# A change to a kernel

A Trainium2 kernel in raw Bass. Each change is traced through the code before it is run; then its result is given, and at the end why.

## The inputs

The reference program's inputs, by name, type and shape:

~~~text
L0_attn_a_x: float32 [8, 256, 128]
L0_attn_a_Wq: float32 [128, 128]
L0_attn_a_Wk: float32 [128, 128]
L0_attn_a_Wv: float32 [128, 128]
L0_attn_a_Wo: float32 [128, 128]
L0_attn_b_w_qkv: float32 [128, 3072]
L0_attn_b_w_out: float32 [1024, 128]
L0_ffn_gate_w: float32 [8, 128]
L0_ffn_gate_b: float32 [8]
L0_ffn_w1: float32 [8, 256, 128]
L0_ffn_b1: float32 [8, 256]
L0_ffn_w3: float32 [8, 256, 128]
L0_ffn_b3: float32 [8, 256]
L0_ffn_w2: float32 [8, 128, 128]
L0_ffn_b2: float32 [8, 128]
L0_ffn_sw1: float32 [256, 128]
L0_ffn_sb1: float32 [256]
L0_ffn_sw3: float32 [256, 128]
L0_ffn_sb3: float32 [256]
L0_ffn_sw2: float32 [128, 128]
L0_ffn_sb2: float32 [128]
L1_attn_a_W_Q: float32 [128, 128]
L1_attn_a_W_K: float32 [128, 128]
L1_attn_a_W_V: float32 [128, 128]
L1_attn_a_W_O: float32 [128, 128]
L1_attn_b_W_up: float32 [128, 256]
L1_attn_b_b_up: float32 [256]
L1_attn_b_conv_w: float32 [128, 3]
L1_attn_b_conv_b: float32 [128]
L1_attn_b_W_delta: float32 [128, 128]
L1_attn_b_b_delta: float32 [128]
L1_attn_b_W_B: float32 [128, 64]
L1_attn_b_b_B: float32 [64]
L1_attn_b_W_C: float32 [128, 64]
L1_attn_b_b_C: float32 [64]
L1_attn_b_A_log: float32 [128, 64]
L1_attn_b_D_skip: float32 [128]
L1_attn_b_W_down: float32 [128, 128]
L1_attn_b_b_down: float32 [128]
L1_ffn_gate_w: float32 [32, 128]
L1_ffn_w_gate_up: float32 [32, 128, 128]
L1_ffn_w_down: float32 [32, 64, 128]
L1_ffn_shared_w_gate_up: float32 [128, 128]
L1_ffn_shared_w_down: float32 [64, 128]
~~~

## The kernel

This version passes the check below. Parts that the changes do not touch are left out, as marked.

~~~python
from contextlib import ExitStack
import concourse.bass as bass
from concourse import mybir
LAYERS = 8
PASSES = 4
ALU = mybir.AluOpType
ACT = mybir.ActivationFunctionType
AX_X = mybir.AxisListType.X
F32 = mybir.dt.float32
BF16 = mybir.dt.bfloat16
F32R = mybir.dt.float32r
P = 128
T = 512
NT = T // P
L = 256
NB = T // L
H = 16
DA = 8
DB = 64
E0, K0 = 8, 2
E1, K1 = 32, 4
# ... lines 22 to 27 left out
    for name, width in parts:
# ... lines 29 to 50 left out
def up_tables():
    return [layout([(f"{w}{e}", P) for e in range(E0 + 1) for w in ("w1g", "w3g", "w1l", "w3l")]),
            layout([(f"{w}{p}", P) for p in range(E1 // 2) for w in ("g", "u")])]
class Core:
    def __init__(self, nc, ctx, const_in, half_in, weights_in, up_in):
        self.nc, self.ctx = nc, ctx
        self.const_in, self.half_in, self.weights_in, self.up_in = const_in, half_in, weights_in, up_in
        self.const_at, self.half_at, self.group_at = tables()
        sb = self.sb
        self.const = sb("const", [P, self.const_at[1]])
        self.half = sb("half", [P, self.half_at[1]], BF16)
        self.weights = {g: sb(f"weights{g}", [P, self.group_at[g][1]]) for g in (3, 4, 5)}
        self.up_at = up_tables()
        self.up_high, self.up_low, self.up_whole = {}, {}, {}
# ... lines 65 to 69 left out
        self.base = sb("base", [P, 2, E1])
        self.banks = ctx.enter_context(nc.psum_tensor("banks", [P, 8, 512], F32))
        self.bank = [self.banks[:, i, :] for i in range(8)]
        self.tokens = [ctx.enter_context(nc.semaphore(f"tokens{p}")) for p in range(PASSES)]
        self.half_loaded = ctx.enter_context(nc.semaphore("half_loaded"))
        self.loaded_first = ctx.enter_context(nc.semaphore("loaded_first"))
        self.loaded = ctx.enter_context(nc.semaphore("loaded"))
        self.w_loaded = [ctx.enter_context(nc.semaphore(f"w_loaded{g}")) for g in range(6)]
        self.up_loaded = [ctx.enter_context(nc.semaphore(f"up_loaded{n}")) for n in range(2)]
# ... lines 79 to 82 left out
    def sb(self, name, shape, dt=F32):
        return self.ctx.enter_context(self.nc.sbuf_tensor(name, shape, dt, side="left"))
    def hold_weights(self, ctx, groups):
        for g in groups:
            self.weights[g] = ctx.enter_context(
                self.nc.sbuf_tensor(f"weights{g}", [P, self.group_at[g][1]], F32, side="left"))
    def hold_up(self, ctx, n):
# ... lines 90 to 95 stand in the diff
    def room(self, number):
        home, side = ExitStack(), ("right", "left")[number % 2]
        def sb(name, shape, dt=F32):
            return home.enter_context(self.nc.sbuf_tensor(f"{name}_{number}", shape, dt, side=side))
        return home, sb
    def table(self, act, name):
        if self.table_set != name:
            act.preload_act_table_set(name)
            self.table_set = name
    def load_tables(self, sp):
        rest = self.const_at[0]["cosq"][0]
        sp.dma_start(self.weights[0][:], self.weights_in[0]).then_inc(self.w_loaded[0], 16)
        sp.dma_start(self.const[:, rest:], self.const_in[:, rest:]).then_inc(self.loaded, 16)
        sp.dma_start(self.up_whole[0][:], self.up_in[0]).then_inc(self.up_loaded[0], 16)
        sp.dma_start(self.half[:], self.half_in).then_inc(self.half_loaded, 16)
        for g in range(1, 6):
            sp.dma_start(self.weights[g][:], self.weights_in[g]).then_inc(self.w_loaded[g], 16)
    def c(self, name):
        at, width = self.const_at[0][name]
        return self.const[:, at:at + width]
    def h(self, name):
        at, width = self.half_at[0][name]
        return self.half[:, at:at + width]
    def w(self, g, name):
        at, width = self.group_at[g][0][name]
        return self.weights[g][:, at:at + width]
    def up_parts(self, n, name):
        at, width = self.up_at[n][0][name]
        return self.up_high[n][:, at:at + width], self.up_low[n][:, at:at + width]
    def semaphores(self, layer, names):
        self.generations.pop(0).close()
        self.generations.append(self.ctx.enter_context(ExitStack()))
        self.opened += 1
        return {n: self.generations[-1].enter_context(self.nc.semaphore(f"{layer}{self.opened}_{n}")) for n in names}
# ... lines 130 to 146 left out
        def link(ins):
            self.count += 1
            ins.then_inc(self.sem, 1)
            engine.wait_ge(self.sem, self.count)
        return link
class Following:
    def __init__(self, piece, engine, nxt, host):
        self.piece, self.engine, self.done = piece, engine, 0
        self.count = nxt.pieces if nxt else 0
        self.upto = nxt.within[host] if nxt else []
    def slot(self, n):
        while self.done < self.count and self.done < self.upto[n]:
            self.piece(self.engine, 0, self.done)
            self.done += 1
    def rest(self):
# ... lines 162 to 171 left out
def keep_clock(k, pe, n, bank=5):
    for _ in range(n):
        pe.matmul(k.bank[bank][:], k.h("identb"), k.half[:, 0:512], start=True, stop=True)
def turn_in(k, x_in, nxt):
# ... lines 176 to 178 left out
    with ExitStack() as ctx:
        tok = ctx.enter_context(nc.sbuf_tensor("tok_in", [P, PASSES, NT, P], F32, side="left"))
        block = ctx.enter_context(nc.Block(no_gpsimd_drain=True))
# ... lines 182 to 226 left out
def turn_out(k, x_out):
    nc = k.nc
    s = k.semaphores("turn_out", ["turned", "copied", "stored"])
    with ExitStack() as ctx:
        tok = ctx.enter_context(nc.sbuf_tensor("tok_out", [P, PASSES, NT, P], F32, side="left"))
        block = ctx.enter_context(nc.Block(no_gpsimd_drain=True))
# ... lines 233 to 255 left out
PREP = ["n_cent", "n_sq", "n_copy", "n_var", "n_ln", "n_rstd", "n_out", "x_high", "x_low"]
# ... lines 257 to 263 left out
def prepare_scalar(k, act, s, p, n):
    if n == 0:
# ... lines 266 to 269 left out
        act.activation(k.xc[:], k.bank[7][:], ACT.Copy).then_inc(s["n_copy"], 1)
    if n == 1:
        act.wait_ge(s["n_var"], p + 1)
        k.table(act, "natural_log_exp_and_others")
        act.activation(k.sq[:], k.bank[7][:], ACT.Ln, bias=k.c("eps")).then_inc(s["n_ln"], 1)
        act.wait_ge(s["n_ln"], p + 1)
        act.activation(k.sq[:], k.sq[:], ACT.Exp, scale=-0.5).then_inc(s["n_rstd"], 1)
def prepare_gpsimd(k, pool, s, p):
    pool.wait_ge(s["n_rstd"], p + 1)
    pool.tensor_tensor(k.xn[:, p % 2, :], k.xc[:], k.sq[:], ALU.mult).then_inc(s["n_out"], 1)
def cut_scalar(k, act, s, p, x_high):
    act.wait_ge(s["n_out"], p + 1)
    act.activation(x_high[:, p % 2, :], k.xn[:, p % 2, :], ACT.Copy).then_inc(s["x_high"], 1)
# ... lines 283 to 286 left out
ROUTE = ["logits", "r_diff", "r_exp", "r_mask", "r_count", "r_split", "r_turned", "r_rows"]
# ... lines 288 to 302 left out
def route_turn(k, pe, s, p, split):
    pe.wait_ge(s["r_split"], p + 1)
    rows = split.shape[2]
# ... lines 306 to 312 left out
def route_vector(k, dve, s, link, buf, p, n, experts, choices, bias, seg, cap):
    E = experts
# ... lines 315 to 319 left out
    cw = buf["cw"][:, :, 0:E]
    W = buf["cw"].shape[2]
# ... lines 322 to 361 left out
        link(dve.tensor_copy(part(0), buf["cw"][:]))
        link(dve.tensor_tensor(buf["rest"][:], buf["cw"][:], part(0), ALU.subtract))
        link(dve.tensor_copy(part(1), buf["rest"][:]))
        link(dve.tensor_tensor(buf["rest"][:], buf["rest"][:], part(1), ALU.subtract))
        dve.tensor_copy(part(2), buf["rest"][:]).then_inc(s["r_split"], 1)
    if n == 5:
        dve.wait_ge(s["r_turned"], p + 1)
        rows = 3 * W
        dve.tensor_copy(buf["rows"][0:rows, p % 2, :], k.bank[7][:].bitcast(BF16)[0:rows, 0:T]) \
# ... lines 371 to 376 left out
    buf["cw"], buf["rest"] = sb("r_cw", [P, NT, width]), sb("r_rest", [P, NT, width])
    buf["split"] = sb("r_split", [P, NT, 3 * width], BF16)
    buf["rows"] = sb("r_rows", [P, 2, T], BF16)
# ... lines 380 to 382 left out
def linear_attention(k, number):
    nc = k.nc
    G, N = 0, DA
    ALL = PASSES * N
    width, step = k.up_at[0][1], 4 * P
    cuts = [slice(at, at + step) for at in range(0, width, step)]
# ... lines 389 to 391 left out
    links = Chain(s["links"])
    home, sb = k.room(number)
    q, qn, kk = sb("lin_q", [P, T]), sb("lin_qn", [P, 2, T]), sb("lin_k", [P, 2, T])
    q_low, k_low = sb("lin_q_low", [P, T]), sb("lin_k_low", [P, T])
    ksum, prod, inv = sb("lin_ksum", [P, T]), sb("lin_prod", [P, T]), sb("lin_inv", [P, T])
# ... lines 397 to 421 left out
        link = links.on(act)
# ... lines 423 to 437 left out
    def gpsimd(pool, p, n):
        if n == 1:
            prepare_gpsimd(k, pool, s, p)
        if n == 4:
            pool.wait_ge(s["ksum"], p + 1)
            pool.tensor_tensor(prod[:], ksum[:], q[:], ALU.mult).then_inc(s["prod"], 1)
        if n == 6:
            pool.wait_ge(s["inv"], p + 1)
            pool.tensor_tensor(qn[:, p % 2, :], q[:], inv[:], ALU.mult).then_inc(s["qn"], 1)
# ... lines 447 to 473 left out
    def programs(nxt, block, kv, state, weighted):
# ... lines 475 to 521 left out
        def _(pool):
            follow = Following(nxt.gpsimd, pool, nxt, "lin")
            for g in range(ALL):
# ... lines 525 to 536 left out
                if e in (2, 5, 7) and p < 3:
                    i = 3 * p + (2, 5, 7).index(e)
                    pool.wait_ge(s["up_high"], i + 1)
                    pool.tensor_tensor(k.up_low[0][:, cuts[i]], k.up_whole[0][:, cuts[i]],
                                       k.up_high[0][:, cuts[i]].bitcast(F32), ALU.subtract).then_inc(s["up_low"], 1)
            follow.rest()
        @block.vector
        def _(dve):
            follow = Following(nxt.vector, dve, nxt, "lin")
            def residual(p):
                dve.wait_ge(s["y"], N * (p + 1))
                dve.tensor_tensor(k.x[:, p, :], k.x[:, p, :], k.bank[6][:], ALU.add).then_inc(s["done"], 1)
            for g in range(ALL):
                p, e = g // N, g % N
                dve.wait_ge(s["v"], g + 1)
                dve.tensor_tensor(kv[:, g % 2, :], k.bank[g % 2][:], kk[:, p % 2, :], ALU.mult).then_inc(s["kv"], 1)
# ... lines 553 to 566 left out
def biased_ffn(k, number):
    nc = k.nc
    G, N, W = 1, E0 + 1, E0 + 1
    CW = (4, 6)
    ALL = PASSES * N
    s = k.semaphores("ffn0", ["dve", "h", "cw", "h1", "h3", "gate", "linear", "tanh", "act", "down",
                              "cw_turned", "cw_rows", "summed", "done"] + PREP + ROUTE)
    w = lambda name: k.w(G, name)
    links = Chain(s["dve"])
    home, sb = k.room(number)
# ... lines 577 to 579 left out
    def tensor(pe, p, n):
        if n == 0:
            if p == 0:
                pe.wait_ge(k.loaded, 16)
                pe.wait_ge(k.half_loaded, 16)
                pe.wait_ge(k.w_loaded[G], 16)
# ... lines 586 to 599 left out
    def scalar(act, p, n):
# ... lines 601 to 608 left out
        if n == 8:
            act.wait_ge(s["cw_turned"], p + 1)
            act.activation(cwr[0:W, p % 2, :], k.bank[7][0:W, :], ACT.Copy).then_inc(s["cw_rows"], 1)
    def gpsimd(pool, p, n):
        if n == 2:
            prepare_gpsimd(k, pool, s, p)
    def vector(dve, p, n):
        link = links.on(dve)
        if n == 0 and p == 0:
            dve.wait_ge(k.w_loaded[G], 16)
# ... lines 619 to 626 left out
    def run(nxt):
        s1 = [sb(f"ffn0_s1{c}", [P, 2, T]) for c in "gl"]
        hg, hl = sb("ffn0_hg", [P, 2, T]), sb("ffn0_hl", [P, 2, T])
        th = sb("ffn0_th", [P, 2, T])
        p1 = sb("ffn0_p1", [P, T])
# ... lines 632 to 634 left out
    def programs(nxt, block, s1, hg, hl, th, p1, a):
# ... lines 636 to 639 left out
        def _(pe):
# ... lines 641 to 657 left out
            def spread_weights(g):
# ... lines 659 to 663 left out
                pe.matmul(k.bank[CW[g % 2]][:], k.h("sel0")[0:3 * W, e * P:(e + 1) * P], buf["rows"][0:3 * W, p % 2, :],
                          start=True, stop=True).then_inc(s["cw"], 1)
            def down(g):
                p, e = g // N, g % N
                pe.wait_ge(s["act"], g + 1)
                if e == 0 and p >= 1:
                    pe.wait_ge(s["done"], p)
                pe.matmul(k.bank[5][:], w(f"w2{e}"), a[:, g % 2, :], start=(e == 0), stop=False) \
                    .then_inc(s["down"], 1)
                if e == N - 1:
                    pe.wait_ge(s["cw_rows"], p + 1)
                    pe.matmul(k.bank[5][:], w("b2")[0:W, :], cwr[0:W, p % 2, :], start=False, stop=True) \
                        .then_inc(s["summed"], 1)
# ... lines 677 to 690 left out
        def _(act):
            follow = Following(nxt.scalar, act, nxt, "ffn0")
            act.wait_ge(k.w_loaded[G], 16)
            k.table(act, "exp_and_others")
            def first(g, c):
# ... lines 696 to 699 left out
                act.activation(s1[c][:, g % 2, :], k.bank[2 * c][:], ACT.Identity,
                               bias=w("b1" + "gl"[c])[:, e:e + 1]).then_inc(s["h1"], 1)
            first(0, 0)
            first(0, 1)
            for g in range(ALL):
# ... lines 705 to 707 left out
                act.wait_ge(s["gate"], g + 1)
                if g >= 2:
                    act.wait_ge(s["act"], g - 1)
                act.activation(th[:, g % 2, :], hg[:, g % 2, :], ACT.Tanh, scale=ALPHA / 2).then_inc(s["tanh"], 1)
# ... lines 712 to 719 left out
        def _(pool):
            follow = Following(nxt.gpsimd, pool, nxt, "ffn0")
            for g in range(ALL):
                pool.wait_ge(s["h3"], 2 * g + 1)
                pool.tensor_scalar(hg[:, g % 2, :], hg[:, g % 2, :], LIMIT, -BIG, ALU.min, ALU.max) \
                    .then_inc(s["gate"], 1)
# ... lines 726 to 734 left out
        def _(dve):
            link = links.on(dve)
            follow = Following(nxt.vector, dve, nxt, "ffn0")
            def hidden(g):
                e = g % N
                for c, h in enumerate((hg, hl)):
                    dve.wait_ge(s["h1"], 2 * g + c + 1)
                    dve.wait_ge(s["h"], 4 * g + 2 * c + 2)
                    dve.scalar_tensor_tensor(h[:, g % 2, :], k.bank[2 * c + 1][:], w("b3" + "gl"[c])[:, e:e + 1],
                                             s1[c][:, g % 2, :], ALU.add, ALU.mult).then_inc(s["h3"], 1)
            def residual(p):
                dve.wait_ge(s["summed"], p + 1)
                dve.tensor_tensor(k.x[:, p, :], k.x[:, p, :], k.bank[5][:], ALU.add).then_inc(s["done"], 1)
            hidden(0)
            hidden(1)
            for g in range(ALL):
                dve.wait_ge(s["tanh"], g + 1)
                link(dve.scalar_tensor_tensor(p1[:], th[:, g % 2, :], 1.0, hg[:, g % 2, :], ALU.add, ALU.mult))
                dve.wait_ge(s["linear"], g + 1)
                link(dve.scalar_tensor_tensor(p1[:], hl[:, g % 2, :], 1.0, p1[:], ALU.add, ALU.mult))
                if g + 2 < ALL:
                    hidden(g + 2)
                dve.wait_ge(s["cw"], g + 1)
                if g >= 2:
                    dve.wait_ge(s["down"], g - 1)
                dve.tensor_tensor(a[:, g % 2, :], p1[:], k.bank[CW[g % 2]][:], ALU.mult).then_inc(s["act"], 1)
                dve.wait_ge(s["act"], g + 1)
                if g >= N and g % N == 0:
                    residual(g // N - 1)
                if g // N + 1 < PASSES:
                    vector(dve, g // N + 1, g % N)
                else:
                    follow.slot(g % N)
            residual(PASSES - 1)
            follow.rest()
    return Stage(s, home, N, {"lin": (1, 2, 3, 4, 5, 6, 7, 9), "wide": (0,) * 7 + (1, 3, 3, 3, 4, 4, 5, 7, 8)},
                 tensor, scalar, gpsimd, vector, run, prepared)
def rotary_attention(k, number):
    nc = k.nc
    G = 3
    NS = 4 * 2 * NB
    ALL = PASSES * NS
    RING, DEEP = 3, 3
# ... lines 778 to 784 stand in the diff
    table = lambda name: spread(k.c(name), [P, NB, L], 1)
    two = lambda ap: ap.rearrange("p (b t) -> p b t", b=NB)
    home, sb = k.room(number)
    vm = sb("rot_v_by_head", [P, 2, NT, H, 4 * DA])
    q, kk, km = sb("rot_q", [P, 2, T]), sb("rot_k", [P, T]), sb("rot_km", [P, 2, 4, T])
    t1, t2 = sb("rot_t1", [P, T]), sb("rot_t2", [P, T])
    def tensor(pe, p, n):
        if n == 6:
            if p == 0:
                pe.wait_ge(k.loaded, 16)
                pe.wait_ge(k.w_loaded[G], 16)
            if p >= 1:
                pe.wait_ge(s["vm"], p)
            if p >= 2:
                pe.wait_ge(s["done"], p - 1)
# ... lines 800 to 829 left out
    def gpsimd(pool, p, n):
        if n == 5 and p == 0:
            pool.memset(vm[:], 0.0).then_inc(s["cleared"], 1)
        if n == 8:
            prepare_gpsimd(k, pool, s, p)
        if n == 10:
            pool.wait_ge(s["roped"], 4 * p + 2)
            pool.tensor_tensor(q[:, p % 2, :], t1[:], t2[:], ALU.add).then_inc(s["q"], 1)
        if n == 12:
            pool.wait_ge(s["roped"], 4 * p + 4)
            pool.tensor_tensor(kk[:], t1[:], t2[:], ALU.add).then_inc(s["k"], 1)
            pool.wait_ge(s["k"], p + 1)
            for c in range(4):
                pool.tensor_scalar(km[:, p % 2, c, :], kk[:], k.c("rows")[:, c:c + 1], 1.0, ALU.mult, ALU.mult) \
                    .then_inc(s["km"], 1)
    def vector(dve, p, n):
        if 9 <= n < 13:
# ... lines 847 to 852 left out
            dve.tensor_tensor(two((t1, t2)[c % 2][:]), two(k.bank[7]), table(("cosq", "sinq", "cosk", "sink")[c]),
                              ALU.mult).then_inc(s["roped"], 1)
    def run(nxt):
        pin = sb("rot_pin", [P, RING, 2, 3 * P])
        pt = sb("rot_pt", [P, 2, 2, 3 * P])
        low = sb("rot_low", [P, RING, 2, 2])
        den, inv = sb("rot_den", [P, 2, NT, H]), sb("rot_inv", [P, NT, H])
        wide = sb("rot_wide", [P, NT, H, DA])
        shares, ot = sb("rot_shares", [P, T]), sb("rot_ot", [P, T])
# ... lines 862 to 864 left out
    def programs(nxt, block, pin, pt, low, den, inv, wide, shares, ot):
# ... lines 866 to 870 left out
        def _(pe):
            follow = Following(nxt.tensor, pe, nxt, "rot")
            def ahead(p, n):
# ... lines 874 to 876 left out
                if n == 6:
                    pe.wait_ge(s["vm"], PASSES)
                    pe.wait_ge(s["done"], PASSES - 1)
# ... lines 880 to 908 left out
            def weigh(i):
# ... lines 910 to 912 left out
                if i % NS == 0 and p >= 1:
                    pe.wait_ge(s["ot"], p)
# ... lines 915 to 922 left out
            def turn_shares(p):
                pe.wait_ge(s["wide"], p + 1)
# ... lines 925 to 931 left out
                ins.then_inc(s["wide_t"], 1)
            def output(p):
                pe.wait_ge(s["ot"], p + 1)
                pe.wait_ge(s["shares"], p + 1)
                pe.matmul(k.bank[7][:], w("wo"), ot[:], start=True, stop=True).then_inc(s["y"], 1)
            for i in range(ALL + DEEP):
                p, slot = i // NS, i % NS
# ... lines 939 to 944 left out
                if i < ALL:
                    ahead(p + 1, slot)
# ... lines 947 to 951 left out
            keep_clock(k, pe, WARM["residual"], bank=3)
        @block.scalar
        def _(act):
            follow = Following(nxt.scalar, act, nxt, "rot")
            def shared(p):
                act.wait_ge(s["wide_t"], p + 1)
                act.activation(shares[:], k.bank[7][:], ACT.Copy).then_inc(s["shares"], 1)
            for i in range(ALL):
                p, b, c, jj = stage(i)
                act.wait_ge(s["max"], i + 1)
                if i >= RING:
                    act.wait_ge(s["turned"], i - RING + 1)
                if i % NS == 0 and p >= 2:
                    act.wait_ge(s["inv"], p - 1)
                for m in range(2):
                    for t in range(2):
                        head = 4 * (2 * jj + m) + c
                        ins = act.activation(pin[:, i % RING, m, tiles[t]], k.bank[2 * (i % 2) + m][:, tiles[t]], ACT.Exp,
                                             bias=low[:, i % RING, t, m:m + 1],
# ... lines 971 to 975 left out
                    scalar(act, p + 1, i % NS)
                else:
                    follow.slot(i % NS)
            follow.rest()
            shared(PASSES - 1)
        @block.gpsimd
# ... lines 982 to 987 stand in the diff
            for p in range(PASSES):
                if p >= 1:
                    for n in range(NS):
                        gpsimd(pool, p, n)
                if p >= 1:
                    widen(p - 1)
                for i in (2 * p, 2 * p + 1):
                    cols = cuts[i]
                    pool.tensor_copy(k.up_high[1][:, cols], k.up_whole[1][:, cols]).then_inc(s["up_high"], 1)
# ... lines 997 to 1002 stand in the diff
        def _(dve):
            follow = Following(nxt.vector, dve, nxt, "rot")
            def ahead(p, n):
                if p < PASSES:
                    vector(dve, p, n)
                else:
                    follow.slot(n)
            def invert(p):
                dve.wait_ge(s["probs"], NS * (p + 1))
                if p >= 1:
                    dve.wait_ge(s["wide"], p)
                dve.reciprocal(inv[:], den[:, p % 2]).then_inc(s["inv"], 1)
            def normalise(p):
                dve.wait_ge(s["pv"], NS * (p + 1))
                dve.wait_ge(s["shares"], p + 1)
                if p >= 1:
                    dve.wait_ge(s["y"], p)
                dve.tensor_tensor(ot[:], k.bank[6][:], shares[:], ALU.mult).then_inc(s["ot"], 1)
            def residual(p):
                dve.wait_ge(s["y"], p + 1)
                dve.tensor_tensor(k.x[:, p, :], k.x[:, p, :], k.bank[7][:], ALU.add).then_inc(s["done"], 1)
            for i in range(ALL + DEEP):
                p, slot = i // NS, i % NS
                if p >= 1 and slot == DEEP and i < ALL:
                    normalise(p - 1)
                if p >= 1 and slot == 5:
                    residual(p - 1)
# ... lines 1030 to 1051 left out
def wide_attention(k, number):
    nc = k.nc
    G, HP = 2, H // 2
    NS = HP * NB
    ALL = PASSES * NS
    RING = 3
    s = k.semaphores("wide", ["proj", "moved", "v", "v_in", "scores", "max", "probs", "rden", "scaled", "turned",
                              "pt", "pv", "ot", "y", "done"] + PREP)
    at, _ = k.group_at[G][0]["wqkv"]
    wcol = lambda n: k.weights[G][:, at + n * P:at + (n + 1) * P]
    pair_of = lambda i: (i // NS, i % NS // NB, i % NB)
    home, sb = k.room(number)
# ... lines 1064 to 1094 left out
    def move(act, n):
# ... lines 1096 to 1099 left out
        act.activation(part[:, r, :], k.bank[7][:], ACT.Copy,
                       scale=float(DB) ** -0.5 if n % 2 == 0 else 1.0).then_inc(s["moved"], 1)
# ... lines 1102 to 1108 left out
    def tensor(pe, p, n):
        if n == 0:
            pe.wait_ge(k.w_loaded[G], 16)
# ... lines 1112 to 1123 left out
    def gpsimd(pool, p, n):
        if n == 2:
            prepare_gpsimd(k, pool, s, 0)
# ... lines 1127 to 1129 left out
    def run(nxt):
        pin = sb("wide_pin", [P, RING, 2, T])
        pt = sb("wide_pt", [P, 2, 2, T])
        low, den, rden = sb("wide_low", [P, RING, 4]), sb("wide_den", [P, RING, 4]), sb("wide_rden", [P, RING, 4])
        ot = sb("wide_ot", [P, HP, T])
        with nc.Block(no_gpsimd_drain=True) as block:
            programs(nxt, block, pin, pt, low, den, rden, ot)
    def programs(nxt, block, pin, pt, low, den, rden, ot):
# ... lines 1138 to 1141 left out
        def _(pe):
            follow = Following(nxt.tensor, pe, nxt, "wide")
# ... lines 1144 to 1148 left out
            def scores(i):
# ... lines 1150 to 1154 left out
                for t in range(2):
                    for m in range(2):
                        rows = slice(64 * m, 64 * m + 64)
# ... lines 1158 to 1171 left out
            def weigh(i):
# ... lines 1173 to 1175 left out
                if b == 0 and i >= 2:
                    pe.wait_ge(s["ot"], i // 2)
                if i % NS == 0 and p >= 1:
                    pe.wait_ge(s["done"], p)
# ... lines 1180 to 1184 left out
            def output(p):
                pe.wait_ge(s["ot"], HP * (p + 1))
# ... lines 1187 to 1224 left out
        def _(act):
            follow = Following(nxt.scalar, act, nxt, "wide")
            move(act, 2)
            for i in range(ALL + 2):
# ... lines 1229 to 1231 left out
                if i < ALL:
                    act.wait_ge(s["max"], i + 1)
                    if i >= RING:
                        act.wait_ge(s["turned"], i - RING + 1)
                    for m in range(2):
                        for t in range(2):
                            cols, n = slice(t * L, (t + 1) * L), 2 * m + t
                            ins = act.activation(pin[:, i % RING, m, cols], k.bank[2 * (i % 2) + m][:, cols], ACT.Exp,
                                                 bias=low[:, i % RING, n:n + 1],
# ... lines 1241 to 1248 left out
                if i >= 2 and i % 2 == 1:
# ... lines 1250 to 1253 left out
                    act.activation(ot[:, pair % HP, :], k.bank[6][:], ACT.Copy).then_inc(s["ot"], 1)
# ... lines 1255 to 1271 left out
        def _(dve):
            follow = Following(nxt.vector, dve, nxt, "wide")
            def residual(p):
                dve.wait_ge(s["y"], p + 1)
                dve.tensor_tensor(k.x[:, p, :], k.x[:, p, :], k.bank[6][:], ALU.add).then_inc(s["done"], 1)
            def invert(i):
                dve.wait_ge(s["probs"], i + 1)
                dve.reciprocal(rden[:, i % RING, :], den[:, i % RING, :]).then_inc(s["rden"], 1)
            for i in range(ALL + 2):
# ... lines 1281 to 1289 left out
                if i < ALL:
                    dve.wait_ge(s["scores"], i + 1)
                    dve.tensor_reduce(low[:, i % RING, :],
# ... lines 1293 to 1298 left out
                if p == PASSES - 1:
                    follow.slot(at_slot)
                if i >= NS + 2 and (i - 2) % NS == 0 and i < ALL + 2:
                    residual(p - 1)
            residual(PASSES - 1)
            follow.rest()
    return Stage(s, home, 9, {"ffn0": (1, 2, 3, 4, 5, 6, 7, 8, 9)}, tensor, scalar, gpsimd, vector, run)
def capped_ffn(k, number):
# ... lines 1307 to 1315 stand in the diff
    home, sb = k.room(number)
    buf = route_buffers(sb, E1, E1, k.base[:, number // 7, :])
    x_high, x_low = sb("ffn1_x_high", [P, 2, T], F32R), sb("ffn1_x_low", [P, 2, T], F32R)
    def tensor(pe, p, n):
        if n == 0:
            if p == 0:
                pe.wait_ge(k.w_loaded[G], 16)
# ... lines 1323 to 1327 left out
        if n == 5:
            route_logits(k, pe, s, p, G, E1)
        if n == 10:
            route_counts(k, pe, s, p, E1, buf["mask"])
# ... lines 1332 to 1342 left out
    def gpsimd(pool, p, n):
        if n == 3:
            prepare_gpsimd(k, pool, s, p)
    def vector(dve, p, n):
        link = links.on(dve)
        if n == 4:
            cut_vector(k, dve, s, p, x_high, x_low)
        if n in (5, 6, 7, 8, 11, 13):
# ... lines 1351 to 1361 stand in the diff
            if nxt and nxt.sync:
                nxt.sync(sp, 0)
        @block.tensor
        def _(pe):
            follow = Following(nxt and nxt.tensor, pe, nxt, "ffn1")
            def ahead(p, n):
# ... lines 1368 to 1372 left out
                follow.slot(n)
# ... lines 1374 to 1389 left out
            def spread_weights(g):
                p, n = g // N, g % N
                c = p * (N - 1) + n - 1
                if n == 1:
                    pe.wait_ge(s["r_rows"], p + 1)
                if c >= 2:
                    pe.wait_ge(s["act"], g - 1 if n >= 3 else g - 2)
                pe.matmul(k.bank[CW[c % 2]][:], k.h("sel1")[0:3 * E1, (n - 1) * P:n * P],
# ... lines 1398 to 1409 stand in the diff
            up(3)
            for g in range(ALL):
                if 1 <= g < ALL - 3:
                    up(g + 3)
# ... lines 1414 to 1446 stand in the diff
            follow = Following(nxt and nxt.vector, dve, nxt, "ffn1")
            def hidden(g):
                rows = slice(0, rows_of(g % N))
                i, o = g % 2, p1[:, g % RING, :]
                dve.wait_ge(s["tanh"], g + 1)
                dve.scalar_tensor_tensor(o[rows], th[rows, i, :], 1.0, k.bank[i][rows, :], ALU.add, ALU.mult) \
                    .then_inc(s["g_read"], 1)
                dve.wait_ge(s["g_read"], g + 1)
                dve.wait_ge(s["u"], g + 1)
                dve.tensor_tensor(o[rows], o[rows], k.bank[2 + i][rows, :], ALU.mult).then_inc(s["u_read"], 1)
            def weigh(g):
                p, n = g // N, g % N
# ... lines 1459 to 1465 stand in the diff
                else:
                    dve.wait_ge(s["cw"], c + 1)
                    dve.tensor_tensor(a[:, g % 2, :], o, k.bank[CW[c % 2]][:], ALU.mult).then_inc(s["act"], 1)
            def residual(p):
                dve.wait_ge(s["down"], (p + 1) * N)
                dve.tensor_tensor(k.x[:, p, :], k.x[:, p, :], k.bank[5][:], ALU.add).then_inc(s["done"], 1)
            hidden(0)
            hidden(1)
            weigh(0)
            hidden(2)
            hidden(3)
# ... lines 1477 to 1486 stand in the diff
                    follow.slot(g % N)
            residual(PASSES - 1)
            follow.rest()
    return Stage(s, home, N, {"rot": (0,) * 6 + (1, 3, 5, 7, 8, 10, 11, 12, 14, 17),
                              "ssm": (0,) * 8 + tuple(min(N, n // 3 + 1) for n in range(56))},
                 tensor, scalar, gpsimd, vector, run, prepared)
def state_space(k, number):
# ... lines 1494 to 1497 left out
    ALL = PASSES * NP
    s = k.semaphores("ssm", ["left", "left_in", "right", "right_in", "tanh_r", "conv", "tanh_c", "x", "delta", "z", "e", "u",
                             "ln", "b", "b_in", "c", "c_in", "gate", "ready", "rest", "split", "packed0", "packed1", "packed2", "packed3",
                             "bc", "a", "da", "dbx", "h", "hc", "red", "gated", "down", "dve", "acts", "resets", "done"] + PREP)
    w = lambda name: k.w(G, name)
    links, acts = Chain(s["dve"]), Chain(s["acts"])
# ... lines 1504 to 1513 stand in the diff
    def spot(i):
        return i % NP // 16, i % 16
    def sync(sp, p):
        sp.wait_ge(s["split"], 6 * (p + 1))
        if p >= 2:
            sp.wait_ge(s["bc"], 2 * NP * (p - 1))
# ... lines 1520 to 1523 left out
    def tensor(pe, p, n):
        if n == 7:
            if p == 0:
                pe.wait_ge(k.half_loaded, 16)
                pe.wait_ge(k.w_loaded[G], 16)
            if p >= 1:
                pe.wait_ge(s["c_in"], p)
            if p >= 2:
                pe.wait_ge(s["done"], p - 1)
# ... lines 1533 to 1535 left out
        if n == 15:
            pe.wait_ge(s["n_out"], p + 1)
            pe.matmul(k.bank[7][:], w("left"), k.xn[:, p % 2, :], start=True, stop=True).then_inc(s["left"], 1)
        if n == 17:
            pe.wait_ge(s["left_in"], p + 1)
            pe.matmul(k.bank[7][:], w("right"), k.xn[:, p % 2, :], start=True, stop=True).then_inc(s["right"], 1)
        if n == 27:
            pe.wait_ge(s["x"], p + 1)
            pe.wait_ge(s["right_in"], p + 1)
            pe.matmul(k.bank[7][:], w("delta"), xs[:, p % 2, :], start=True, stop=True).then_inc(s["delta"], 1)
        if n == 30:
            pe.wait_ge(s["z"], p + 1)
            pe.matmul(k.bank[7][:], w("wb"), xs[:, p % 2, :], start=True, stop=True).then_inc(s["b"], 1)
        if n == 33:
            pe.wait_ge(s["b_in"], p + 1)
            pe.matmul(k.bank[7][:], w("wc"), xs[:, p % 2, :], start=True, stop=True).then_inc(s["c"], 1)
    def scalar(act, p, n):
        link = acts.on(act)
        if n == 0 and p == 0:
            act.wait_ge(k.w_loaded[G], 16)
        if n == 7:
            prepare_scalar(k, act, s, p, 0)
        if n == 11:
            prepare_scalar(k, act, s, p, 1)
        if n == 16:
            act.wait_ge(s["left"], p + 1)
            act.activation(left[:, :, 2:L + 2], two(k.bank[7]), ACT.Identity, bias=w("b_left")) \
# ... lines 1563 to 1575 stand in the diff
            act.activation(z[:], k.bank[7][:], ACT.Identity, bias=w("b_delta")).then_inc(s["z"], 1)
        if n == 29:
            act.wait_ge(s["z"], p + 1)
            act.wait_ge(s["x"], p + 1)
            link(act.activation(e[:], z[:], ACT.Abs))
            act.activation(e[:], e[:], ACT.Exp, scale=-1.0).then_inc(s["e"], 1)
        if n == 31:
            act.wait_ge(s["b"], p + 1)
            act.activation(bm[:, p % 2, :], k.bank[7][:], ACT.Identity, bias=w("b_b")).then_inc(s["b_in"], 1)
        if n == 34:
            act.wait_ge(s["c"], p + 1)
            act.activation(cm[:, p % 2, :], k.bank[7][:], ACT.Identity, bias=w("b_c")).then_inc(s["c_in"], 1)
# ... lines 1588 to 1590 left out
        if n in (39, 40):
# ... lines 1592 to 1596 left out
            act.activation(parts[:, v, 0, :], (delta, dx)[v][:], ACT.Copy).then_inc(s["split"], 1)
        if n in (43, 44, 47, 48):
            part, v = (n - 39) // 4, (n - 39) % 4
            act.wait_ge(s["rest"], 4 * p + 2 * (part - 1) + v + 1)
            act.activation(parts[:, v, part, :], rest[:, v, :], ACT.Copy).then_inc(s["split"], 1)
    def gpsimd(pool, p, n):
        if n == 12:
            prepare_gpsimd(k, pool, s, p)
        if n in (41, 42, 45, 46):
            part, v = (n - 41) // 4, (n - 41) % 2
            whole = (delta, dx)[v][:] if part == 0 else rest[:, v, :]
            pool.wait_ge(s["split"], 6 * p + 2 * part + v + 1)
            pool.tensor_tensor(rest[:, v, :], whole, parts[:, v, part, :], ALU.subtract).then_inc(s["rest"], 1)
    taps = w("conv_w")
    def vector(dve, p, n):
        link = links.on(dve)
        if n == 0 and p == 0:
            dve.wait_ge(k.w_loaded[G], 16)
            link(dve.memset(left[:, :, 0:2], 0.0))
        if n == 17:
            dve.wait_ge(s["left_in"], p + 1)
            link(dve.tensor_scalar(two(conv[:]), left[:, :, 0:L], taps[:, 0:1], w("conv_b"), ALU.mult, ALU.add))
        if n == 18:
            link(dve.scalar_tensor_tensor(two(conv[:]), left[:, :, 1:L + 1], taps[:, 1:2], two(conv[:]),
                                          ALU.mult, ALU.add))
        if n == 19:
            dve.scalar_tensor_tensor(two(conv[:]), left[:, :, 2:L + 2], taps[:, 2:3], two(conv[:]),
# ... lines 1624 to 1635 stand in the diff
            dve.tensor_scalar(u[:], e[:], 1.0, None, ALU.add).then_inc(s["u"], 1)
        if n == 32:
            dve.wait_ge(s["u"], p + 1)
            link(dve.scalar_tensor_tensor(fix[:], u[:], 1.0, e[:], ALU.subtract, ALU.subtract))
        if n == 36:
            dve.wait_ge(s["ln"], p + 1)
            link(dve.tensor_tensor(fix[:], ln[:], fix[:], ALU.subtract))
        if n == 37:
            dve.scalar_tensor_tensor(delta[:], z[:], 0.0, fix[:], ALU.max, ALU.add).then_inc(s["ready"], 1)
        if n == 38:
            dve.wait_ge(s["ready"], 2 * p + 1)
            dve.tensor_tensor(dx[:], delta[:], xs[:, p % 2, :], ALU.mult).then_inc(s["ready"], 1)
    def run(nxt):
# ... lines 1649 to 1651 left out
        with nc.Block(no_gpsimd_drain=True) as block:
            programs(nxt, block, y, gated, dbx, h, hc)
    def programs(nxt, block, y, gated, dbx, h, hc):
# ... lines 1655 to 1660 left out
        def _(pe):
# ... lines 1662 to 1682 left out
            def project(p):
# ... lines 1684 to 1688 left out
                pe.matmul(k.bank[7][:], w("down"), gated[:], start=True, stop=True).then_inc(s["down"], 1)
            pe.wait_ge(s["resets"], 1)
            for i in range(ALL + HOLD):
# ... lines 1692 to 1699 left out
                elif i < ALL:
                    if i % NP == 8:
                        pe.wait_ge(s["done"], PASSES - 1)
# ... lines 1703 to 1707 left out
        def _(act):
# ... lines 1709 to 1711 left out
            for i in range(ALL):
                act.wait_ge(s["bc"], 2 * i + 1)
                spot_i = two(k.bank[DELTA[i % AHEAD]])[:, :, 1:]
                act.activation(spot_i, spot_i, ACT.Exp, scale=k.a_neg[:, i % NP:i % NP + 1]).then_inc(s["da"], 1)
# ... lines 1716 to 1737 left out
        def _(dve):
# ... lines 1739 to 1741 left out
            dve.tensor_scalar(k.a_neg[:], k.a_neg[:], -1.0, None, ALU.mult).then_inc(s["a"], 1)
# ... lines 1743 to 1751 left out
            def residual(p):
                dve.wait_ge(s["down"], p + 1)
                dve.scalar_tensor_tensor(k.x[:, p, :], k.bank[7][:], w("b_down"), k.x[:, p, :], ALU.add, ALU.add) \
                    .then_inc(s["done"], 1)
            for i in range(ALL + 1):
                if i < ALL:
# ... lines 1758 to 1762 left out
                    dve.tensor_tensor(dbx[:, i % AHEAD, :], k.bank[DELTA_X[i % AHEAD]][:], bm[:, i // NP % 2, :], ALU.mult) \
                        .then_inc(s["dbx"], 1)
                if i >= 1:
# ... lines 1766 to 1770 left out
                    dve.tensor_tensor_scan(h[:, n % HOLD, :], k.bank[DELTA[n % AHEAD]][:], dbx[:, n % AHEAD, :], 0.0,
                                           ALU.mult, ALU.add).then_inc(s["h"], 1)
                if i < ALL:
                    if i >= NP and i % NP == HOLD - 1:
                        finish(i // NP - 1)
                    if i >= NP and i % NP == HOLD + 2:
                        residual(i // NP - 1)
                    if i < ALL - NP:
                        vector(dve, i // NP + 1, i % NP)
                    else:
                        follow.slot(i % NP)
            follow.rest()
            finish(PASSES - 1)
            residual(PASSES - 1)
    return Stage(s, home, NP, {"ffn1": (8, 12, 13, 17, 19, 20, 23, 26, 29, 32, 36, 39, 41, 43, 45, 47, NP)},
                 tensor, scalar, gpsimd, vector, run, sync=sync)
def hybrid_kernel(nc, x_in, const_in, half_in, weights_in, up_in, x_out):
    with ExitStack() as ctx:
        k = Core(nc, ctx, const_in, half_in, weights_in, up_in)
        first, second = ExitStack(), ExitStack()
        k.hold_weights(first, (0, 1, 2))
        k.hold_up(first, 0)
        k.s_in = k.semaphores("turn_in", ["turned", "copied"])
        present = PLAN[0](k, 0)
        k.hold_whole(present.home, 0, "right")
        turn_in(k, x_in, present)
        for n in range(LAYERS):
# ... lines 1798 to 1803 stand in the diff
            present = following
        second.close()
        turn_out(k, x_out)
PLAN = [linear_attention, biased_ffn, wide_attention, biased_ffn,
        rotary_attention, capped_ffn, state_space, capped_ffn]
def kernel(**inputs):
# ... lines 1810 to 1812 left out
    const_at, half_at, group_at = tables()
# ... lines 1814 to 1817 left out
    def put(packed, where, name, a, rows=slice(0, P)):
        at, width = where[name]
        packed[rows, at:at + width] = a
# ... lines 1821 to 1830 left out
    scale = 1.0 / np.sqrt(np.float64(DA))
    cos, sin = np.cos(angle.astype(np.float64)), np.sin(angle.astype(np.float64)) * sign
    put(const, const_at[0], "cosq", cos * scale)
    put(const, const_at[0], "sinq", sin * scale)
# ... lines 1835 to 1872 left out
    def lay_up(n, name, a):
        at, width = up_tables()[n][0][name]
        ups[n][:, at:at + width] = a
    def lay(g, name, a):
        at, width = group_at[g][0][name]
# ... lines 1878 to 1945 left out
~~~

## The check

Each version is built for the chip and then run in the instruction-level simulator with its race detector on. The run must end, and the outputs must be finite and agree with the reference within bounds. A version can fail by a data race, a semaphore race, a deadlock, NaN or inf, wrong values, a read of memory that it has not written, or a refusal by the build. The simulator fills memory that was never written with NaN and refuses most reads of bytes that still belong to an earlier tile.

## Change 1, to the kernel above

~~~diff
--- before.py
+++ after.py
@@ -90,6 +90,10 @@
         width = self.up_at[n][1]
         self.up_high[n] = ctx.enter_context(self.nc.sbuf_tensor(f"up_high{n}", [P, width], F32R, side="left"))
         self.up_low[n] = ctx.enter_context(self.nc.sbuf_tensor(f"up_low{n}", [P, width], F32R, side="left"))
+    def hold_down(self, ctx):
+        width = E1 // 2 * P
+        self.down_high = ctx.enter_context(self.nc.sbuf_tensor("down_high", [P, width], F32R, side="left"))
+        self.down_low = ctx.enter_context(self.nc.sbuf_tensor("down_low", [P, width], F32R, side="left"))
     def hold_whole(self, ctx, n, side):
         self.up_whole[n] = ctx.enter_context(
             self.nc.sbuf_tensor(f"up_whole{n}", [P, self.up_at[n][1]], F32, side=side))
@@ -778,7 +782,8 @@
     width, step = k.up_at[1][1], 4 * P
     cuts = [slice(at, at + step) for at in range(0, width, step)]
     s = k.semaphores("rot", ["proj", "roped", "q", "k", "km", "vm", "cleared", "scores", "max", "probs", "turned", "pt", "pv",
-                             "links", "inv", "wide", "wide_t", "shares", "ot", "y", "done", "up_high", "up_low"] + PREP)
+                             "links", "inv", "wide", "wide_t", "shares", "ot", "y", "done", "up_high", "up_low", "down_high",
+                             "down_low"] + PREP)
     w = lambda name: k.w(G, name)
     stage = lambda i: (i // NS, i % NS // 8, i % 8 // 2, i % 2)
     tiles = (slice(0, P), slice(P, 3 * P))
@@ -982,6 +987,8 @@
         def _(pool):
             follow = Following(nxt.gpsimd, pool, nxt, "rot")
             pool.wait_ge(k.up_loaded[1], 16)
+            pool.wait_ge(k.w_loaded[4], 16)
+            down_at, _ = k.group_at[4][0]["d0"]
             def widen(p):
                 pool.wait_ge(s["inv"], p + 1)
                 pool.tensor_copy(wide[:], spread(inv[:], [P, NT, H, DA], 3)).then_inc(s["wide"], 1)
@@ -997,6 +1004,12 @@
                     pool.wait_ge(s["up_high"], i + 1)
                     pool.tensor_tensor(k.up_low[1][:, cols], k.up_whole[1][:, cols],
                                        k.up_high[1][:, cols].bitcast(F32), ALU.subtract).then_inc(s["up_low"], 1)
+                cols = cuts[p]
+                whole = k.weights[4][:, down_at + cols.start:down_at + cols.stop]
+                pool.tensor_copy(k.down_high[:, cols], whole).then_inc(s["down_high"], 1)
+                pool.wait_ge(s["down_high"], p + 1)
+                pool.tensor_tensor(k.down_low[:, cols], whole, k.down_high[:, cols].bitcast(F32), ALU.subtract) \
+                    .then_inc(s["down_low"], 1)
             follow.rest()
             widen(PASSES - 1)
         @block.vector
@@ -1307,9 +1320,10 @@
     nc = k.nc
     G, N = 4, E1 // 2 + 1
     CW = (4, 6)
-    RING = 5
+    RING, LAG = 5, 3
     ALL = PASSES * N
-    s = k.semaphores("ffn1", ["dve", "g", "u", "cw", "tanh", "g_read", "u_read", "act", "down", "done"] + PREP + ROUTE)
+    s = k.semaphores("ffn1", ["dve", "g", "u", "cw", "tanh", "g_read", "u_read", "act", "a_high", "a_low",
+                              "down", "done"] + PREP + ROUTE)
     w = lambda name: k.w(G, name)
     rows_of = lambda n: 64 if n == 0 else P
     links = Chain(s["dve"])
@@ -1351,11 +1365,13 @@
             route_vector(k, dve, s, link, buf, p, (5, 6, 7, 8, 11, 13).index(n), E1, K1, None, "seg1", True)
     def prepared(pe):
         pe.wait_ge(s["r_rows"], 1)
+    routed = lambda g: g // N * (N - 1) + max(0, g % N - 1)
     def run(nxt):
+        a_high, a_low = sb("ffn1_a_high", [P, LAG, T], F32R), sb("ffn1_a_low", [P, LAG, T], F32R)
         th, p1, a = sb("ffn1_th", [P, 2, T]), sb("ffn1_p1", [P, RING, T]), sb("ffn1_a", [P, 2, T])
         with nc.Block(no_gpsimd_drain=True) as block:
-            programs(nxt, block, th, p1, a)
-    def programs(nxt, block, th, p1, a):
+            programs(nxt, block, th, p1, a, a_high, a_low)
+    def programs(nxt, block, th, p1, a, a_high, a_low):
         @block.sync
         def _(sp):
             k.zero_stale(sp, s)
@@ -1398,12 +1414,21 @@
                           buf["rows"][0:3 * E1, p % 2, :], start=True, stop=True).then_inc(s["cw"], 1)
             def down(g):
                 p, n = g // N, g % N
-                pe.wait_ge(s["act"], g + 1)
                 if n == 0 and p >= 1:
                     pe.wait_ge(s["done"], p)
-                rows = rows_of(n)
-                pe.matmul(k.bank[5][:], w("sd" if n == 0 else f"d{n - 1}")[0:rows, :], a[0:rows, g % 2, :],
-                          start=(n == 0), stop=(n == N - 1)).then_inc(s["down"], 1)
+                if n == 0:
+                    pe.wait_ge(s["act"], g + 1)
+                    pe.matmul(k.bank[5][:], w("sd")[0:64, :], a[0:64, g % 2, :], start=True, stop=False) \
+                        .then_inc(s["down"], 1)
+                    return
+                c = routed(g)
+                high, low = k.down_high[:, (n - 1) * P:n * P], k.down_low[:, (n - 1) * P:n * P]
+                pe.wait_ge(s["a_high"], c + 1)
+                pe.matmul(k.bank[5][:], high, a_high[:, c % LAG, :], start=False, stop=False)
+                pe.matmul(k.bank[5][:], low, a_high[:, c % LAG, :], start=False, stop=False)
+                pe.wait_ge(s["a_low"], c + 1)
+                pe.matmul(k.bank[5][:], high, a_low[:, c % LAG, :], start=False, stop=(n == N - 1)) \
+                    .then_inc(s["down"], 1)
             up(0)
             up(1)
             up(2)
@@ -1414,33 +1439,56 @@
                 ahead(g // N + 1, g % N)
                 if g % N:
                     spread_weights(g)
-                if g >= 1:
-                    down(g - 1)
-            down(ALL - 1)
+                if g >= LAG:
+                    down(g - LAG)
+            for g in range(ALL - LAG, ALL):
+                down(g)
             follow.rest()
             keep_clock(k, pe, WARM["residual"], bank=3)
         @block.scalar
         def _(act):
             follow = Following(nxt and nxt.scalar, act, nxt, "ffn1")
             k.table(act, "exp_and_others")
+            def cut_a(g):
+                if g % N == 0:
+                    return
+                c = routed(g)
+                act.wait_ge(s["act"], g + 1)
+                if g > LAG:
+                    act.wait_ge(s["down"], g - LAG)
+                act.activation(a_high[:, c % LAG, :], a[:, g % 2, :], ACT.Copy).then_inc(s["a_high"], 1)
             for g in range(ALL):
                 rows, i = rows_of(g % N), g % 2
                 act.wait_ge(s["g"], g + 1)
                 if g >= 2:
                     act.wait_ge(s["g_read"], g - 1)
                 act.activation(th[0:rows, i, :], k.bank[i][0:rows, :], ACT.Tanh, scale=0.5).then_inc(s["tanh"], 1)
+                if g >= 5:
+                    cut_a(g - 5)
                 if g >= 3 and (g - 3) // N + 1 < PASSES:
                     scalar(act, (g - 3) // N + 1, (g - 3) % N)
                 elif g >= 3:
                     follow.slot((g - 3) % N)
                 k.table(act, "exp_and_others")
+            for g in range(ALL - 5, ALL):
+                cut_a(g)
             follow.rest()
             k.table(act, "natural_log_exp_and_others")
         @block.gpsimd
         def _(pool):
             follow = Following(nxt and nxt.gpsimd, pool, nxt, "ffn1")
-            for p in range(1, PASSES):
-                prepare_gpsimd(k, pool, s, p)
+            for g in range(ALL):
+                c = routed(g)
+                if g // N + 1 < PASSES:
+                    gpsimd(pool, g // N + 1, g % N + 2)
+                else:
+                    follow.slot(g % N)
+                if g % N:
+                    pool.wait_ge(s["a_high"], c + 1)
+                    if g > LAG:
+                        pool.wait_ge(s["down"], g - LAG)
+                    pool.tensor_tensor(a_low[:, c % LAG, :], a[:, g % 2, :], a_high[:, c % LAG, :].bitcast(F32),
+                                       ALU.subtract).then_inc(s["a_low"], 1)
             follow.rest()
         @block.vector
         def _(dve):
@@ -1459,7 +1507,9 @@
                 c = p * (N - 1) + n - 1
                 o = p1[:, g % RING, :]
                 dve.wait_ge(s["u_read"], g + 1)
-                if g >= 2:
+                if g >= 2 and (g - 2) % N:
+                    dve.wait_ge(s["a_low"], routed(g - 2) + 1)
+                elif g >= 2:
                     dve.wait_ge(s["down"], g - 1)
                 if n == 0:
                     dve.tensor_scalar(a[0:64, g % 2, :], o[0:64], 0.5, None, ALU.mult).then_inc(s["act"], 1)
@@ -1477,10 +1527,10 @@
             for g in range(ALL):
                 if 1 <= g < ALL - 3:
                     hidden(g + 3)
+                if g >= N and g % N == LAG - 1:
+                    residual(g // N - 1)
                 if g:
                     weigh(g)
-                if g >= N and g % N == 0:
-                    residual(g // N - 1)
                 if g // N + 1 < PASSES:
                     vector(dve, g // N + 1, g % N)
                 else:
@@ -1504,10 +1554,12 @@
     home, sb = k.room(number)
     two = lambda ap: ap.rearrange("p (b t) -> p b t", b=NB)
     left = sb("ssm_left", [P, NB, L + 2])
-    right, gate = sb("ssm_right", [P, T]), sb("ssm_gate", [P, 2, T])
-    conv, tc, xs = sb("ssm_conv", [P, T]), sb("ssm_tc", [P, T]), sb("ssm_xs", [P, 2, T])
+    rest = sb("ssm_rest", [P, 2, T])
+    right, tc = rest[:, 0, :], rest[:, 1, :]
+    gate = sb("ssm_gate", [P, 2, T])
+    conv, xs = sb("ssm_conv", [P, T]), sb("ssm_xs", [P, 2, T])
     z, e, u, ln, fix = (sb(f"ssm_{name}", [P, T]) for name in ("z", "e", "u", "ln", "fix"))
-    delta, dx, rest = sb("ssm_delta", [P, T]), sb("ssm_dx", [P, T]), sb("ssm_rest", [P, 2, T])
+    delta, dx = sb("ssm_delta", [P, T]), sb("ssm_dx", [P, T])
     parts = sb("ssm_parts", [P, 2, 3, T], BF16)
     packed = sb("ssm_packed", [P, 2, 2, 4, T], BF16)
     bm, cm = sb("ssm_bm", [P, 2, T]), sb("ssm_cm", [P, 2, T])
@@ -1563,13 +1615,13 @@
                 .then_inc(s["left_in"], 1)
         if n == 18:
             act.wait_ge(s["right"], p + 1)
-            act.activation(right[:], k.bank[7][:], ACT.Identity, bias=w("b_right")).then_inc(s["right_in"], 1)
+            act.activation(right, k.bank[7][:], ACT.Identity, bias=w("b_right")).then_inc(s["right_in"], 1)
         if n == 21:
             k.table(act, "exp_and_others")
             act.wait_ge(s["right_in"], p + 1)
-            act.activation(gate[:, p % 2, :], right[:], ACT.Tanh, scale=0.5).then_inc(s["tanh_r"], 1)
+            act.activation(gate[:, p % 2, :], right, ACT.Tanh, scale=0.5).then_inc(s["tanh_r"], 1)
             act.wait_ge(s["conv"], p + 1)
-            act.activation(tc[:], conv[:], ACT.Tanh, scale=0.5).then_inc(s["tanh_c"], 1)
+            act.activation(tc, conv[:], ACT.Tanh, scale=0.5).then_inc(s["tanh_c"], 1)
             k.table(act, "natural_log_exp_and_others")
         if n == 28:
             act.wait_ge(s["delta"], p + 1)
@@ -1624,12 +1676,12 @@
                                      ALU.mult, ALU.add).then_inc(s["conv"], 1)
         if n == 23:
             dve.wait_ge(s["tanh_c"], p + 1)
-            link(dve.scalar_tensor_tensor(conv[:], tc[:], 1.0, conv[:], ALU.add, ALU.mult))
+            link(dve.scalar_tensor_tensor(conv[:], tc, 1.0, conv[:], ALU.add, ALU.mult))
         if n == 24:
             dve.tensor_scalar(xs[:, p % 2, :], conv[:], 0.5, None, ALU.mult).then_inc(s["x"], 1)
         if n == 25:
             dve.wait_ge(s["tanh_r"], p + 1)
-            dve.scalar_tensor_tensor(gate[:, p % 2, :], gate[:, p % 2, :], 1.0, right[:], ALU.add, ALU.mult) \
+            dve.scalar_tensor_tensor(gate[:, p % 2, :], gate[:, p % 2, :], 1.0, right, ALU.add, ALU.mult) \
                 .then_inc(s["gate"], 1)
         if n == 31:
             dve.wait_ge(s["e"], p + 1)
@@ -1798,6 +1850,7 @@
             if n == 4:
                 first.close()
                 k.hold_up(second, 1)
+                k.hold_down(second)
             following = PLAN[n + 1](k, n + 1) if n + 1 < LAYERS else None
             present.run(following)
             present.home.close()
~~~

### Trace

1. The diff in order.
- `hold_down`: adds `down_high`, `down_low`, [128, 2048] F32R, left side.
- Rotary semaphores: adds `down_high`, `down_low`. The rotary pool cuts four pieces of `weights[4]` from `d0`.
- `capped_ffn`: `LAG` = 3; semaphores `a_high`, `a_low`; buffers `a_high`, `a_low` [128, 3, 512] F32R; `routed(g)`.
- PE: `down(g)` becomes three matmuls into bank 5 and runs three iterations late.
- Act: `cut_a(g - 5)`, with a tail of five. Pool: `a_low`, with the preparation pieces interleaved. DVE: `weigh` waits on `a_low`; `residual` moves to `g % N == 2`.
- `state_space`: `right`, `tc` become views of `rest`.
- Main: `k.hold_down(second)` at n == 4.

2. Weight cut. `E1 // 2 * P` = 2048 columns. `cuts[p]` has step 512, so p = 0..3 covers 0..2047. `w_loaded[4]` is waited at 16 first, and `down_low` waits `down_high` at p + 1. PE waits for the `wide` of `widen(PASSES - 1)`, which stands behind the last cut in the pool's program, before the rotary block ends and the FFN's own block reads either half, and `second` stays open until after layer 7. Whether `d0`..`d15` lie side by side is set in left-out lines. The new buffers add 16 KiB plus 12 KiB per partition, and `state_space` gives back 4 KiB; the total cannot be formed from the printed lines.

3. Operand legality. GpSimd reads and writes only SBUF here. The routed matmuls pair F32R with F32R into fp32 PSUM. `start=True` is only on `sd`, and `stop` on the last low product. Bank 5 has one open group per pass, and `down(17)` waits `done` >= 1. Nothing is illegal here.

4. Can the moved residual deadlock? N = 17, ALL = 68. At DVE g = 19, `residual(0)` wants `down` >= 17, that is `down(16)`, in PE iteration 19. That iteration has `up(22)` and `spread_weights(19)`, which wants `act` >= 17, given by `weigh(16)`. `a_low` for 16 needs `cut_a(16)` in act iteration 21, whose tanh needs `up(21)` from PE iteration 18. Then `weigh(19)` wants `down` >= 18: `down(17)` in PE iteration 20, whose `done` wait the residual has already met. No cycle in the printed lines.

5. Can the rest of the pipeline deadlock? `weigh(g)` wants `a_low` of g - 2, hence `cut_a(g - 2)` in act iteration g + 3, behind tanh(g + 3). DVE has already run `hidden(g + 3)`, so that tanh is done. In the last pass, before `state_space`, the pool's slot 15 (g = 66) runs piece 45, which needs `split` from act pieces 43 and 44. Act's loop ends at slot 13 (43 pieces), so those come in `follow.rest()` after `cut_a(67)`. `cut_a(67)` needs `weigh(67)`, which needs `a_low` of 65, issued by the pool before g = 66. Closed.

6. `a` ring of 2. `weigh(g)` overwrites slot g % 2, read for g - 2 by act (`a_high`) and pool (`a_low`). The wait `routed(g - 2) + 1` on `a_low` covers both, since the pool waited for `a_high` first. When g - 2 is a multiple of 17, the reader is `down(g - 2)`, and `down` >= g - 1 covers it.

7. `a_high` ring of 3. Writer: `act.activation(a_high[:, c % LAG, :], ...)` under `if g > LAG: act.wait_ge(s["down"], g - LAG)`. Every `down` increments once, so `down(j)` is finished at count j + 1. For n = 1..3 of a later pass, c - 3 belongs to g - 4, and count g - 3 suffices. For n >= 4, c - 3 belongs to g - 3, and the needed count is g - 2. The wait gives g - 3. For g = 4, c = 3, slot 0, last held by g = 1: `down(1)` is the second increment, but the wait asks for 1. Is the read of `down(g - 3)` ordered some other way?

8. In the act loop it is. `cut_a(4)` stands in act iteration 9, behind `act.wait_ge(s["g"], 10)`. `up(9)` is issued in PE iteration 6, after `down(2)` in iteration 5. The Trainium skill (TensorE) states that matmuls complete in program order, so `down(1)` is over. A middle trip, g = 30 (n = 13): act iteration 35 needs `up(35)`, from PE iteration 32, behind `down(28)`; the slot's reader is `down(27)`. Covered too.

9. The tail `for g in range(ALL - 5, ALL): cut_a(g)` has no further `s["g"]` wait. The last is 68, from `up(67)` in PE iteration 64, issued after `down(60)`.
- `cut_a(63)`: previous holder 60; `down(60)` precedes `up(67)`. Ordered.
- `cut_a(64)`: c = 60, slot 0; previous c = 57, g = 61. It waits `down` >= 61, met by `down(60)`, and `act` >= 65. `weigh(64)` needs `spread_weights(64)`, which stands before `down(61)` in PE iteration 64. Not ordered.
- `cut_a(67)`: c = 63, slot 0; previous c = 60, g = 64. It waits `down` >= 64, met by `down(63)`, and `act` >= 68. `weigh(67)` needs `spread_weights(67)`, issued before `down(64)` in iteration 67.

10. Does another path order `down(64)` before `cut_a(67)`? `weigh(67)` also waits `a_low` of 65, whose pool instruction waits `down` >= 62. The waits on `u_read` and `tanh` lead back to `up(67)` at the latest. The next stage's pieces reached by slot 13 on act depend on PE slot 10, iteration 61. None reaches `down(64)`. Its two reads of `a_high[:, 0, :]` and act's write to the same bytes have no edge. The `a_low` slot has the same gap: the pool's extra wait is also `g - LAG`, so its write meets the third matmul of `down(64)`.

11. `state_space` alias. Pool pieces 41 and 42 write `rest` after `split`, which follows DVE's `ready` from pieces 37 and 38; DVE's reads of `tc` and `right` (23, 25) lie earlier in that strict FIFO queue. Act's rewrite at piece 18 of the next pass follows its own reads at 47 and 48, which waited for the pool's last writes and whose `split` counts lead back to act: SP waits `split` before its copies raise `packed`, PE waits `packed` before it raises `bc`, and act waits `bc` before that piece. Closed.

12. Weighing. No cycle, illegal operand or unwritten read shows. The fault is the ring count in `cut_a` and its twin in the pool: one short for n >= 4, hidden in the loop by the `g` wait and bare for the last four cuts of the first capped FFN. Real timing may still let the matmuls finish first, so values could be right, but nothing orders the accesses. The forecast is a data race on `a_high` between the ScalarE write and the TensorE read.

Verdict before the run: it fails with a data race (chance of passing: 13 in 100).

### Result

The version failed with a data race.

~~~text
RaceCondition: Single-core race (core 0)
WRITE(ffn1_a_high_5) without proper synchronization with prior op READ(ffn1_a_high_5) which is PE instruction #4345, but this WRITE is only synchronized with PE instructions through #4343.
Prior Instruction I-12761 :  PE Matmult out=[dt.float32@banks_set+2560:[[4096, 128], [1, 512]]] in=[dt.float32r@ffn1_a_high_5_set:[[1536, 128], [1, 512]], dt.float32r@down_low_set+1152:[[2048, 128], [1, 128]]] start_tensor_calc=False stop_tensor_calc=False tile_size=(128, 128) tile_position=(0, 0) 
Current Instruction I-13266 : ACT Activation wait:S[ffn17_down]>=61 out=[dt.float32r@ffn1_a_high_5_set:[[1536, 128], [1, 512]]] in=[dt.float32@ffn1_a_5_set:[[1024, 128], [1, 512]], 0, 1, 0] func=ActivationFunctionType.Copy  update:S[ffn17_a_high]++1
~~~

## Trying a fix

Step 9 found it at `cut_a(64)`: the current ACT instruction waits `down` >= 61, while the prior PE read, #4345, takes `down_low` column 1152, so n = 10 and g = 61, whose `down` is increment 62. Step 10's twin in the pool needs the same count.

~~~diff
--- before.py
+++ after.py
@@ -1456,5 +1456,5 @@
                 act.wait_ge(s["act"], g + 1)
                 if g > LAG:
-                    act.wait_ge(s["down"], g - LAG)
+                    act.wait_ge(s["down"], g - LAG + 1)
                 act.activation(a_high[:, c % LAG, :], a[:, g % 2, :], ACT.Copy).then_inc(s["a_high"], 1)
             for g in range(ALL):
@@ -1487,5 +1487,5 @@
                     pool.wait_ge(s["a_high"], c + 1)
                     if g > LAG:
-                        pool.wait_ge(s["down"], g - LAG)
+                        pool.wait_ge(s["down"], g - LAG + 1)
                     pool.tensor_tensor(a_low[:, c % LAG, :], a[:, g % 2, :], a_high[:, c % LAG, :].bitcast(F32),
                                        ALU.subtract).then_inc(s["a_low"], 1)
~~~

Count g - 2 covers `down(g - 3)`, the latest possible holder of either slot, including passes where it is g - 4. The stricter wait closes no printed cycle: `cut_a(67)` needs `down(64)`, which needs `a_low` of 64, issued before the pool's slot 15 waits for act. Space is unchanged. The main risk is a second fault in the state-space alias or the last stages, which the first one may have hidden. Chance of passing: 80 in 100.

The patched version passed the check.

The pass confirms that the raised counts remove the reported race and let no second fault show; the patched version was not run on a chip. It cures the fault and gives up no part of the change. For n = 1..3 of later passes the count is one above the holder's, but the `g` wait already orders that. The first try's "needs the same count" is too strong for the pool: its `a_high` wait carries ACT's order, and that hunk was not tested alone.

## Why change 1 failed

Rule, from the code: a ring slot may be rewritten only after the reader of its previous holder, and `down(j)` is finished at count j + 1. Before the change, `a` was the only ring here read by `down`, and `weigh` waited `down` >= g - 1, which is exactly `down(g - 2)`.

The engines run unsynchronised (Trainium skill, architecture overview), so the chip has the hazard too. However, the first two matmuls of `down(61)` can start right after `spread_weights(64)`, while ACT still waits for a DVE multiply, so real damage is unclear and not run.

The trace in hindsight. Steps 7 to 9 decided it. One slip is in step 5: "runs piece 45, which needs `split` from act pieces 43 and 44". Recounted, piece 45 waits for `split` 6p + 3, which piece 43 gives; piece 44 serves piece 46. The conclusion there stands. Step 12 places the bare waits in "the last four cuts of the first capped FFN", but the second one runs the same code and has the same gap.

The pool's gap in step 10 is real by the code, though no message names it. The pass of the patched version, whose diff touches only the two `down` waits, settles for the simulator the doubts on deadlock, space, operands and the `rest` alias. Step 2 left the layout of `d0` onward and the space total to left-out lines.

To carry over. For any ring, and above all one indexed by a counter that skips some stages, compute the stage of the slot's previous holder and see that the rewrite is ordered after that holder's reader, by its completion count or by another wait that carries the order. Check the drain loop after the main loop separately, because waits that covered a short count in the main loop may be absent there.
